# A change to a kernel

A Trainium2 kernel in raw Bass. Each change is traced through the code before it is run; then its result is given, and at the end why.

## The inputs

The reference program's inputs, by name, type and shape:

~~~text
x: float32 [4, 512, 512]
itok_BxS_13_99985: int32 [4, 512]
ctx_2048: float32 [4, 512, 512]
g_xattn: float32 [1]
g_ffn: float32 [1]
L0_ffn_gate_weight: float32 [64, 512]
L0_ffn_Wg: float32 [64, 352, 512]
L0_ffn_Wu: float32 [64, 352, 512]
L0_ffn_Wd: float32 [64, 512, 352]
L0_ffn_Sg: float32 [704, 512]
L0_ffn_Su: float32 [704, 512]
L0_ffn_Sd: float32 [512, 704]
~~~

## The kernel

This version passes the check below. Parts that the changes do not touch are left out, as marked.

~~~python
from contextlib import ExitStack
import concourse.bass as bass
from concourse import mybir
P = 128
ALU = mybir.AluOpType
ACT = mybir.ActivationFunctionType
F32 = mybir.dt.float32
F32R = mybir.dt.float32r
BF16 = mybir.dt.bfloat16
I32 = mybir.dt.int32
U32 = mybir.dt.uint32
X = mybir.AxisListType.X
T, H = 2048, 512
KH = H // P
NTOK = T // P
XE, XF = 4, 512
PER_EXPERT = 25000 // XE
NT = NTOK + XE - 1
E, M = 64, 352
MT = [P, P, M - 2 * P]
CAP = 192
HC = CAP // 2
TOPK, NG, TOPG = 6, 8, 3
GS = E // NG
MS = 704
MST = [P] * 4 + [96] * 2
MSO = [P * min(i, 4) + 96 * max(i - 4, 0) for i in range(6)]
EPS = 1e-5
RW = H + E + 1
FLOOR = -87.3365
BIG = 1e30
SKIP = 2 * T
NOSLOT = 32768
GROUP = 2
NGRP = NTOK // GROUP
GN = GROUP * P
WGU, WD = KH * 2 * M, 3 * H
WE = WGU + WD
SGU, SD = KH * 2 * MS, 6 * H
WX = XE * KH * XF
def at_least(engine, sem, value):
    if not isinstance(value, int) or value > 0:
        engine.wait_ge(sem, value)
def build(nc, x, tid, ctxT, g_x, g_f, gateT, wgu, wdA, wdB, sgu, sdA, sdB, out):
    x1_rows = nc.dram_tensor("x1_rows", [T, 2 * H], F32).ap()
    slots = nc.dram_tensor("slots", [E * CAP, RW], F32).ap()
    last_rows = nc.dram_tensor("last_rows", [E, H], F32).ap()
    ctx = ExitStack()
    with ctx:
        def sem(name):
            return ctx.enter_context(nc.semaphore(name))
        base = (nc.sbuf_base + 63) // 64 * 64
        top = [base]
        def sb(name, shape, dt, at=None):
            size = 1
            for d in shape[1:]:
                size *= d
            size *= 2 if dt == BF16 else 4
            size = (size + 31) // 32 * 32
            offset = top[0] if at is None else at
            t = nc.alloc_sbuf_tensor_at(name, shape, dt, offset=offset)
            if at is None:
                top[0] += size
            return t, offset, offset + size
        def keep(name, shape, dt):
            return sb(name, shape, dt)[0]
        ident = keep("ident", [P, P], F32)
        before = keep("before", [P, P], BF16)
# ... lines 69 to 88 left out
        def region(start):
            at = [start]
            def alloc(name, shape, dt):
                t, _, end = sb(name, shape, dt, at=at[0])
                at[0] = end
                return t
            return alloc
# ... lines 96 to 102 left out
        st6 = a("st6", [P, 2, 6], F32)
# ... lines 104 to 107 left out
        mvA = a("mvA", [P, 2, 2], F32)
# ... lines 109 to 150 left out
        b_ = region(xs_at + 4 * NTOK * RW)
# ... lines 152 to 159 left out
        EW = E + 2
        r_at = [raw_at]
        def ra(name, shape, dt, at=None):
            t, off, end = sb(name, shape, dt, at=r_at[0] if at is None else at)
            if at is None:
                r_at[0] = end
            return t, off
# ... lines 167 to 170 left out
        z4, z4_at = ra("z4", [P, NTOK, EW], F32)
        z5, z5_at = ra("z5", [P, NTOK, EW], F32)
        z7, z7_at = ra("z7", [P, NTOK, EW], F32)
        mask, _ = ra("mask", [P, NTOK, E], BF16)
        pre, _ = ra("pre", [P, NTOK + 1, E], BF16)
        g13r, _ = ra("g13r", [P, NTOK, NG + 5], F32)
        assert r_at[0] <= raw_end
        c_ = region(xs_at)
        xg = c_("xg", [HC, 2, 2, RW], F32)
        xT = c_("xT", [P, 2, 2, KH, CAP], F32R)
        c_ = region(hTg_at)
        actC = c_("actC", [P, 2, 2, 3, CAP], F32R)
        suC = c_("suC", [P, 3, CAP], F32)
        acC = c_("acC", [P, 3, CAP], F32)
        ot = c_("ot", [HC, 2, 2, H], F32)
        wcol = c_("wcol", [HC, 2, 2], F32)
        tokc = c_("tokc", [HC, 2, 2], U32)
        lastS = c_("lastS", [E, H], F32)
        fb = sb("fb", [P, NTOK, H], F32, at=xs_at)[0]
        print("SBUF", top[0], scratch)
        PS = ctx.enter_context(nc.psum_tensor("PS", [P, 8, H], F32))
        s_tid, s_gates, s_gatew = sem("tid_loaded"), sem("gates_loaded"), sem("gatew_loaded")
        s_wx = [sem(f"wx_loaded{e}") for e in range(XE)]
# ... lines 194 to 209 left out
        s_bn1, s_ag1, s_bn2, s_ag2 = sem("stats1"), sem("aggregate1"), sem("stats2"), sem("aggregate2")
# ... lines 211 to 221 left out
        s_tg2, s_ghi, s_glo = sem("h_group_turned"), sem("hTg_hi"), sem("hTg_lo")
        s_gu, s_suB, s_acB = sem("gateup_done"), sem("siluB_ready"), sem("actB_product")
        s_bhi, s_blo, s_dn = sem("actB_hi"), sem("actB_lo"), sem("downB_done")
        s_res = sem("shared_added")
        s_st = [sem(f"out_stored{i}") for i in range(2)]
        s_raw = [sem(f"expert_weights_loaded{i}") for i in range(2)]
        s_xg = [sem(f"expert_rows_loaded{i}") for i in range(2)]
        s_whi, s_wlo = sem("w_hi"), sem("w_lo")
        s_tx, s_xhi, s_xlo = sem("x_turned"), sem("xT_hi"), sem("xT_lo")
        s_cgu, s_csu, s_cac = sem("expert_gateup_done"), sem("expert_silu"), sem("expert_product")
        s_ahi, s_alo, s_cd = sem("expert_act_hi"), sem("expert_act_lo"), sem("expert_down_done")
        s_ot, s_wc = sem("expert_out_ready"), sem("slot_weights_ready")
        s_add = sem("rows_added")
        s_last = [sem(f"last_row_stored{i}") for i in range(2)]
        s_ll, s_f, s_fe, s_fa = sem("last_rows_loaded"), sem("over_done"), sem("over_copied"), sem("over_added")
        SH_CHUNKS = [(k * 2 * MS, 2 * MS, P) for k in range(KH)] + \
                    [(SGU + i * H, H, MST[i]) for i in range(6)]
        W_CHUNKS = [(k * 2 * M, 2 * M, P) for k in range(KH)] + \
                   [(WGU + i * H, H, MT[i]) for i in range(3)]
        x1_tiled = x1_rows.rearrange("(i p) h -> p i h", p=P)
        out_tiled = out.rearrange("(i p) h -> p i h", p=P)
        def w_part(par, part, lo, n, rows_=P):
            o = par * 2 * WE + (part * WGU + lo if lo < WGU else 2 * WGU + part * WD + lo - WGU)
            return parts[0:rows_, o:o + n]
        def sh_part(part, lo, n, rows_=P):
            o = part * (SGU + SD) + lo
            return parts[0:rows_, o:o + n]
        def wait_apart(engine, sem_, value):
            at_least(engine, sem_, value)
            if not isinstance(value, int):
                engine.sem_inc(s_apart, 1)
        CBANK = (6, 7, 2)
        block = ctx.enter_context(nc.Block())
        @block.sync
        def _(sp):
            sp.dma_start(tidi[:, :], tid).then_inc(s_tid, 16)
            for e in range(XE):
                sp.dma_start(raw[:, e * KH * XF:(e + 1) * KH * XF], ctxT[e]).then_inc(s_wx[e], 16)
            sp.dma_start(gates[:, 0:1], g_x.broadcast_to([P, 1])).then_inc(s_gates, 16)
            sp.dma_start(gates[:, 1:2], g_f.broadcast_to([P, 1])).then_inc(s_gates, 16)
            sp.dma_start(gate_w[:, :, :], gateT).then_inc(s_gatew, 16)
# ... lines 263 to 277 left out
            def b2_load(g, gp):
                if not (isinstance(g, int) and g < 2):
                    wait_apart(sp, s_st[gp], (g - gp) * 8)
                src = x1_rows[bass.ds(g * GN, GN), :].rearrange("(q p) h -> p q h", p=P)
                sp.dma_start(xrow[:, gp, :, :], src).then_inc(s_xr[gp], 16)
            def b2_store(g, gp):
                wait_apart(sp, s_res, GROUP * (g + 1))
                dst = out[bass.ds(g * GN, GN), :].rearrange("(q p) h -> p q h", p=P)
                sp.dma_start(dst, xrow[:, gp, :, 0:H]).then_inc(s_st[gp], 16)
# ... lines 287 to 292 left out
            def load_w(e, par):
                wait_apart(sp, s_wlo, 7 * (e - 1) if not isinstance(e, int) or e > 1 else 0)
                o = par * WE
                sp.dma_start(raw[:, o:o + WGU], wgu[bass.ds(e, 1)].rearrange("o p n -> (o p) n")).then_inc(s_raw[par], 16)
                sp.dma_start(raw[:, o + WGU:o + WGU + 2 * H], wdA[bass.ds(e, 1)].rearrange("o p n -> (o p) n")).then_inc(s_raw[par], 16)
                sp.dma_start(raw[0:MT[2], o + WGU + 2 * H:o + WE], wdB[bass.ds(e, 1)].rearrange("o p n -> (o p) n")).then_inc(s_raw[par], 16)
            def load_x(e, par):
                if not isinstance(e, int) or e > 1:
                    wait_apart(sp, s_tx, e - 1)
                    wait_apart(sp, s_wc, 2 * (e - 1))
                src = slots[bass.ds(e * CAP, CAP), :].rearrange("(c p) w -> p c w", p=HC)
                sp.dma_start(xg[:, par, :, :], src).then_inc(s_xg[par], 16)
# ... lines 305 to 320 left out
        def _(pool):
# ... lines 322 to 347 left out
            pool.wait_ge(s_list, 1)
            def rstdA(j):
                pool.wait_ge(s_var, j + 1)
                if j >= 2:
                    pool.wait_ge(s_hn, j - 1)
                pool.tensor_tensor(rsA[:, j % 2:j % 2 + 1], veA[:, j % 2:j % 2 + 1],
                                   minus_half[:, 0:1], ALU.pow).then_inc(s_rstd, 1)
            def gather(j):
                if j >= 2:
                    pool.wait_ge(s_x[j % 2], 16 * (j // 2))
                pool.indirect_dma_start(xs[:, j, :], None, x,
                                        bass.IndirectOffsetOnAxis(ap=list_g[:, j:j + 1], axis=0),
                                        bounds_check=T - 1, oob_is_err=False).then_inc(s_x[j % 2], 16)
            def rstd2(j):
                pool.wait_ge(s_var2, j + 1)
                if j >= 2:
                    pool.wait_ge(s_h2, j - 1)
                pool.tensor_tensor(rs2[:, j % 2:j % 2 + 1], ve2[:, j % 2:j % 2 + 1],
                                   minus_half[:, 0:1], ALU.pow).then_inc(s_rstd2, 1)
            def scatter(j):
                pool.wait_ge(s_h2, j + 1)
                pool.indirect_dma_start(x1_rows, bass.IndirectOffsetOnAxis(ap=list_s[:, j:j + 1], axis=0),
                                        yrow[:, j % 2, :], None, bounds_check=T - 1,
                                        oob_is_err=False).then_inc(s_x1s[j % 2], 16)
            AHEAD = 4
            for j in range(AHEAD):
                gather(j)
            rstdA(0)
            rstdA(1)
            for j in range(NT):
                if j + AHEAD < NT:
                    gather(j + AHEAD)
                if j + 2 < NT:
                    rstdA(j + 2)
                if j >= 1:
                    rstd2(j - 1)
                if j >= 2:
                    scatter(j - 2)
            scatter(NT - 2)
            rstd2(NT - 1)
            scatter(NT - 1)
            pool.wait_ge(s_x1s[0], 16 * ((NT + 1) // 2))
            pool.tensor_copy(rows[:, :, RW - 1:RW], tok_id[:, :].unsqueeze(2)).then_inc(s_row, 1)
# ... lines 391 to 395 left out
            for i in range(NTOK):
                for k in range(TOPK):
                    pool.indirect_dma_start(slots, bass.IndirectOffsetOnAxis(ap=slot_of[:, i, k:k + 1], axis=0),
                                            rows[:, i, :], None, bounds_check=E * CAP - 1,
                                            oob_is_err=False).then_inc(s_disp, 16)
            pool.wait_ge(s_st[0], 16 * NGRP // 2)
            pool.wait_ge(s_st[1], 16 * NGRP // 2)
            def add_rows(e, par):
                pool.wait_ge(s_wc, 2 * (e + 1))
                at_least(pool, s_add, 32 * e)
                for c in range(2):
                    wait_apart(pool, s_ot, 2 * e + c + 1)
                    pool.indirect_dma_start(out, bass.IndirectOffsetOnAxis(ap=tokc[:, par, c:c + 1], axis=0),
                                            ot[:, par, c, :], None, bounds_check=T - 1, oob_is_err=False,
                                            compute_op=ALU.add).then_inc(s_add, 16)
            add_rows(0, 0)
            add_rows(1, 1)
# ... lines 413 to 415 left out
            for r in range(4):
# ... lines 417 to 419 left out
                pool.dma_start(out_tiled[:, 4 * r:4 * r + 4, :], fb[:, 4 * r:4 * r + 4, :],
                               accum_op=ALU.add).then_inc(s_fa, 16)
            pool.wait_ge(s_fa, 64)
        @block.scalar
        def _(act):
# ... lines 425 to 430 left out
            def hi1(j, p):
                act.wait_ge(s_t1, j + 1)
                at_least(act, s_mm1, j - 1 if not isinstance(j, int) or j > 1 else 0)
                nc.scalar.activation(hT[:, p, 0].rearrange("p k n -> p (k n)"), PS[:, 0, :], ACT.Copy).then_inc(s_h1hi, 1)
            def stepA(j, p, more):
                act.wait_ge(s_mm1, j + 1)
                if not isinstance(j, int) or j > 1:
                    act.wait_ge(s_ac, j - 1)
                nc.scalar.activation(suA[:, p, :], PS[:, 2 + p, :], ACT.Silu).then_inc(s_su, 1)
                if more:
                    hi1(j + 1, 1 - p)
                act.wait_ge(s_t2, j + 1)
                if not isinstance(j, int) or j > 1:
                    act.wait_ge(s_mm2, j - 1)
                nc.scalar.activation(aT[:, p, 0].rearrange("p k n -> p (k n)"), PS[:, 1, :], ACT.Copy).then_inc(s_h2hi, 1)
# ... lines 446 to 467 left out
            def hiB(g, gp):
                for q in range(GROUP):
                    act.wait_ge(s_tg2, GROUP * g + q + 1)
                    if not isinstance(g, int) or g > 1:
                        act.wait_ge(s_gu, 6 * (g - 1))
                    elif g == 0:
                        act.wait_ge(s_lg, 4)
                    nc.scalar.activation(hTg[:, gp, 0, :, q * P:(q + 1) * P],
                                         PS[:, q, :].rearrange("p (k n) -> p k n", k=KH), ACT.Copy).then_inc(s_ghi, 1)
            def stepB(g, gp, more):
                for m in range(6):
                    n = 6 * g + m
                    r = MST[m]
                    act.wait_ge(s_gu, n + 1)
                    if not isinstance(g, int) or n > 1:
                        act.wait_ge(s_acB, n - 1)
                    nc.scalar.activation(suB[0:r, m % 2, :], PS[0:r, 2 + m % 2, 0:GN], ACT.Silu).then_inc(s_suB, 1)
                    act.wait_ge(s_acB, n + 1)
                    if not isinstance(g, int) or g > 0:
                        act.wait_ge(s_dn, GROUP * g)
                    nc.scalar.activation(actB[0:r, 0, m, :], acB[0:r, m % 2, :], ACT.Copy).then_inc(s_bhi, 1)
                if more:
                    hiB(g + 1, 1 - gp)
            def over_copy(c):
                act.wait_ge(s_ovT, c + 1)
                nc.scalar.activation(over_wT[:, 4 * c:4 * c + 4, :].rearrange("e i t -> e (i t)"),
                                     PS[0:E, 6 + c % 2, :], ACT.Copy).then_inc(s_ovTc, 1)
            hiB(0, 0)
            act.wait_ge(s_d, 1)
# ... lines 497 to 506 left out
            def hi_w(e, par, k):
                lo, n, r = W_CHUNKS[k]
                nc.scalar.activation(w_part(par, 0, lo, n, r), raw[0:r, par * WE + lo:par * WE + lo + n], ACT.Copy).then_inc(s_whi, 1)
            def wait_w(e, par):
                act.wait_ge(s_raw[par], (e - par) * 24 + 48)
                if not isinstance(e, int) or e > 1:
                    act.wait_ge(s_cd, 2 * (e - 1))
            def hi_x(e, par):
                act.wait_ge(s_tx, e + 1)
                if not isinstance(e, int) or e > 1:
                    act.wait_ge(s_cgu, 3 * (e - 1))
                for b_ in range(2):
                    nc.scalar.activation(xT[:, par, 0, 2 * b_:2 * b_ + 2, :].rearrange("p k n -> p (k n)"),
                                         PS[:, b_, 0:2 * CAP], ACT.Copy).then_inc(s_xhi, 1)
            def stepC(e, par, more):
                if more:
                    wait_w(e + 1, 1 - par)
                    hi_w(e + 1, 1 - par, 0)
                for m in range(3):
                    r = MT[m]
                    act.wait_ge(s_cgu, 3 * e + m + 1)
                    at_least(act, s_cac, 3 * e + m - 2 if not isinstance(e, int) or e > 0 else 0)
                    nc.scalar.activation(suC[0:r, m, :], PS[0:r, CBANK[m], 0:CAP], ACT.Silu).then_inc(s_csu, 1)
                    act.wait_ge(s_cac, 3 * e + m + 1)
                    if not isinstance(e, int) or e > 1:
                        act.wait_ge(s_cd, 2 * (e - 1))
                    nc.scalar.activation(actC[0:r, par, 0, m, :], acC[0:r, m, :], ACT.Copy).then_inc(s_ahi, 1)
                    if more:
                        for k in ((1, 2), (3, 4), (5, 6))[m]:
                            hi_w(e + 1, 1 - par, k)
                if more:
                    hi_x(e + 1, 1 - par)
                act.wait_ge(s_wc, 2 * (e + 1))
                if not isinstance(e, int) or e > 1:
                    act.wait_ge(s_add, 32 * (e - 1))
                    act.wait_ge(s_last[par], (e - par) * 8)
                for c in range(2):
                    act.wait_ge(s_cd, 2 * e + c + 1)
                    nc.scalar.activation(ot[:, par, c, :], PS[0:HC, 4 + c, :], ACT.Copy,
                                         scale=wcol[:, par, c:c + 1]).then_inc(s_ot, 1)
                act.wait_ge(s_ot, 2 * (e + 1))
                act.dma_start(last_rows[bass.ds(e, 1), :], ot[HC - 1:HC, par, 1, :]).then_inc(s_last[par], 16)
# ... lines 549 to 563 left out
            for i in range(NTOK):
                act.wait_ge(s_f, i + 1)
                nc.scalar.activation(fb[:, i, :], PS[:, i % 2, :], ACT.Copy).then_inc(s_fe, 1)
        @block.vector
        def _(dve):
            v = nc.vector
            count = [0]
            def link(ins):
                count[0] += 1
                ins.then_inc(v_a, 1)
                dve.wait_ge(v_a, count[0])
# ... lines 575 to 636 left out
            def bn1(j, p):
                dve.wait_ge(s_x[p], (j - p) * 8 + 16)
                v.bn_stats(st6[:, p, :], xs[:, bass.ds(j, 1), :].rearrange("p o h -> p (o h)")).then_inc(s_bn1, 1)
            def ve1(j, p):
                dve.wait_ge(s_ag1, j + 1)
                if not isinstance(j, int) or j > 1:
                    dve.wait_ge(s_rstd, j - 1)
                v.tensor_scalar(veA[:, p:p + 1], mvA[:, p, 1:2], EPS, None, ALU.add).then_inc(s_var, 1)
            def bn2(j, p):
                dve.wait_ge(s_x1, j + 1)
                v.bn_stats(st2[:, p, :], yrow[:, p, 0:H]).then_inc(s_bn2, 1)
            def var2(j, p):
                dve.wait_ge(s_ag2, j + 1)
                if not isinstance(j, int) or j > 1:
                    dve.wait_ge(s_rstd2, j - 1)
                v.tensor_scalar(ve2[:, p:p + 1], mv2[:, p, 1:2], EPS, None, ALU.add).then_inc(s_var2, 1)
            def norm2(j, p):
                dve.wait_ge(s_rstd2, j + 1)
                v.tensor_scalar(yrow[:, p, H:2 * H], yrow[:, p, 0:H], mv2[:, p, 0:1], rs2[:, p:p + 1],
                                ALU.subtract, ALU.mult).then_inc(s_h2, 1)
            def norm(j, p):
                dve.wait_ge(s_rstd, j + 1)
                if not isinstance(j, int) or j > 1:
                    dve.wait_ge(s_t1, j - 1)
                v.tensor_scalar(hn[:, p, :], xs[:, bass.ds(j, 1), :].rearrange("p o h -> p (o h)"),
                                mvA[:, p, 0:1], rsA[:, p:p + 1], ALU.subtract, ALU.mult).then_inc(s_hn, 1)
            def lo1(j, p):
                dve.wait_ge(s_h1hi, j + 1)
                v.tensor_tensor(hT[:, p, 1].rearrange("p k n -> p (k n)"), PS[:, 0, :],
                                hT[:, p, 0].rearrange("p k n -> p (k n)").bitcast(F32), ALU.subtract).then_inc(s_h1lo, 1)
            def product(j, p):
                dve.wait_ge(s_su, j + 1)
                if not isinstance(j, int) or j > 1:
                    dve.wait_ge(s_t2, j - 1)
                v.tensor_tensor(acA[:, p, :], PS[:, 2 + p, :], suA[:, p, :], ALU.mult).then_inc(s_ac, 1)
            def lo2(j, p):
                dve.wait_ge(s_h2hi, j + 1)
                v.tensor_tensor(aT[:, p, 1].rearrange("p k n -> p (k n)"), PS[:, 1, :],
                                aT[:, p, 0].rearrange("p k n -> p (k n)").bitcast(F32), ALU.subtract).then_inc(s_h2lo, 1)
            def resid(j, p):
                dve.wait_ge(s_mm2, j + 1)
                if not isinstance(j, int) or j > 1:
                    dve.wait_ge(s_x1s[p], (j - p) * 8)
                row = xs[:, bass.ds(j, 1), :].rearrange("p o h -> p (o h)")
                v.scalar_tensor_tensor(yrow[:, p, 0:H], PS[:, 4 + p, :], tg[:, 0:1], row, ALU.mult, ALU.add).then_inc(s_x1, 1)
            for j in range(2):
                bn1(j, j)
                dve.wait_ge(s_bn1, j + 1)
                v.bn_aggr(mvA[:, j, :], st6[:, j, :]).then_inc(s_ag1, 1)
                ve1(j, j)
            norm(0, 0)
            lo1(0, 0)
            def stepA(j, p, more, more2):
                q = 1 - p
                back = not isinstance(j, int) or j > 0
                back2 = not isinstance(j, int) or j > 1
                if more:
                    norm(j + 1, q)
                product(j, p)
                if back2:
                    norm2(j - 2, p)
                if more:
                    lo1(j + 1, q)
                if more2:
                    bn1(j + 2, p)
                if back:
                    resid(j - 1, q)
                    if more2:
                        dve.wait_ge(s_bn1, j + 3)
                    bn2(j - 1, q)
                elif more2:
                    dve.wait_ge(s_bn1, j + 3)
                if more2:
                    v.bn_aggr(mvA[:, p, :], st6[:, p, :]).then_inc(s_ag1, 1)
                    if back:
                        dve.wait_ge(s_bn2, j)
                    ve1(j + 2, p)
                elif back:
                    dve.wait_ge(s_bn2, j)
                if back:
                    v.bn_aggr(mv2[:, q, :], st2[:, q, :]).then_inc(s_ag2, 1)
                lo2(j, p)
                if back:
                    var2(j - 1, q)
            stepA(0, 0, True, True)
            stepA(1, 1, True, True)
            stepA(2, 0, True, True)
            with dve.Fori(0, (NT - 5) // 2) as it:
                stepA(2 * it + 3, 1, True, True)
                stepA(2 * it + 4, 0, True, True)
            stepA(NT - 2, 1, True, False)
            stepA(NT - 1, 0, False, False)
            norm2(NT - 2, 1)
            resid(NT - 1, 0)
            bn2(NT - 1, 0)
            dve.wait_ge(s_bn2, NT)
            v.bn_aggr(mv2[:, 0, :], st2[:, 0, :]).then_inc(s_ag2, 1)
            var2(NT - 1, 0)
            norm2(NT - 1, 0)
            for n_, (lo, n, r) in enumerate(SH_CHUNKS):
                dve.wait_ge(s_shhi, n_ + 1)
                v.tensor_tensor(sh_part(1, lo, n, r), raw[0:r, lo:lo + n],
                                sh_part(0, lo, n, r).bitcast(F32), ALU.subtract).then_inc(s_shlo, 1)
            for c in range(5):
                if c < 4:
# ... lines 742 to 750 left out
            def rlink(ins):
                rcount[0] += 1
                ins.then_inc(v_r, 1)
                dve.wait_ge(v_r, rcount[0])
            def by_tile(t, n=E):
                return t[:, :].unsqueeze(2).broadcast_to([P, NTOK, n])
            def by_expert(t):
                return t[:, :].unsqueeze(1).broadcast_to([P, NTOK, E])
            def each(op, *a_):
                for i in range(NTOK):
                    ins = op(i)
                rlink(ins)
            def r0():
                dve.wait_ge(s_lgc, 4)
                rlink(v.tensor_reduce(mx[:, :], logits[:, :, :], X, ALU.max))
                v.tensor_tensor(z0[:, :, 0:E], logits[:, :, :], by_tile(mx), ALU.subtract).then_inc(s_d, 1)
                dve.wait_ge(s_d, 1)
                v.memset(z4[:, :, E:EW], BIG)
                v.memset(g13[:, :, NG:NG + 5], BIG)
                rlink(v.tensor_scalar(z3[:, :, 0:E], z0[:, :, 0:E], FLOOR, None, ALU.max))
                rlink(v.tensor_reduce(g13[:, :, 0:NG], z3[:, :, 0:E].rearrange("p i (g s) -> p i g s", g=NG), X, ALU.max))
            def r1():
                each(lambda i: v.max(g8[:, i, :], g13[:, i, :]))
                each(lambda i: v.match_replace(g13r[:, i, :], g8[:, i, :], g13[:, i, :], -BIG))
                rlink(v.tensor_scalar(pen[:, :, :], g13r[:, :, 0:NG], -BIG, BIG, ALU.is_equal, ALU.mult))
                rlink(v.tensor_scalar(g8[:, :, :], pen[:, :, :], FLOOR, None, ALU.add))
                rlink(v.tensor_tensor(z4[:, :, 0:E].rearrange("p i (g s) -> p i g s", g=NG),
                                      z3[:, :, 0:E].rearrange("p i (g s) -> p i g s", g=NG),
                                      g8[:, :, :].unsqueeze(3).broadcast_to([P, NTOK, NG, GS]), ALU.min))
            def r2():
                each(lambda i: v.max(key8[:, i, :], z4[:, i, :]))
                each(lambda i: v.match_replace(z5[:, i, :], key8[:, i, :], z4[:, i, :], -BIG))
                v.memset(pre[:, 0, :], 0.0)
                rlink(v.tensor_scalar(mask[:, :, :], z5[:, :, 0:E], -BIG, None, ALU.is_equal))
            def r3():
                for i in range(NTOK):
                    rlink(v.tensor_tensor(pre[:, i + 1, :], pre[:, i, :], mask[:, i, :], ALU.add))
                v.memset(sm[:, :], 0.0).then_inc(s_pre, 1)
            def r4():
                dve.wait_ge(s_exp, 1)
                dve.wait_ge(s_pre, 1)
                rlink(v.tensor_reduce(sm[:, :], z1[:, :, 0:E], X, ALU.add))
                rlink(v.reciprocal(rc[:, :], sm[:, :]))
                rlink(v.tensor_tensor(z2[:, :, 0:E], z1[:, :, 0:E], by_tile(rc), ALU.mult))
                dve.wait_ge(s_cnt, 1)
                v.tensor_scalar(cm1[:, :], PS[:, 6, 0:E], -1.0, None, ALU.add).then_inc(s_cm1, 1)
# ... lines 797 to 812 left out
            def r6():
                rlink(v.tensor_tensor(z4[:, :, 0:E], mask[:, :, :], z0[:, :, 0:E], ALU.subtract))
                v.tensor_tensor(over_w[:, :, :], z4[:, :, 0:E], z2[:, :, 0:E], ALU.mult).then_inc(s_over, 1)
            pieces = [r0, r1, r2, r3, r4, r5, r6]
            def loB(g, gp):
                for q in range(GROUP):
                    dve.wait_ge(s_ghi, GROUP * g + q + 1)
                    v.tensor_tensor(hTg[:, gp, 1, :, q * P:(q + 1) * P], PS[:, q, :].rearrange("p (k n) -> p k n", k=KH),
                                    hTg[:, gp, 0, :, q * P:(q + 1) * P].bitcast(F32), ALU.subtract).then_inc(s_glo, 1)
            def residB(g, gp):
                for q in range(GROUP):
                    dve.wait_ge(s_dn, GROUP * g + q + 1)
                    v.scalar_tensor_tensor(xrow[:, gp, q, 0:H], PS[:, 4 + q, :], tg[:, 1:2], xrow[:, gp, q, 0:H],
                                           ALU.mult, ALU.add).then_inc(s_res, 1)
            def stepB(g, gp, more, routing=()):
                for m in range(6):
                    n, r = 6 * g + m, MST[m]
                    dve.wait_ge(s_suB, n + 1)
                    if not isinstance(g, int) or n > 1:
                        dve.wait_ge(s_bhi, n - 1)
                    v.tensor_tensor(acB[0:r, m % 2, :], PS[0:r, 2 + m % 2, GN:2 * GN], suB[0:r, m % 2, :], ALU.mult).then_inc(s_acB, 1)
                    dve.wait_ge(s_bhi, n + 1)
                    v.tensor_tensor(actB[0:r, 1, m, :], acB[0:r, m % 2, :], actB[0:r, 0, m, :].bitcast(F32),
# ... lines 836 to 849 left out
            stepB(NGRP - 1, 1, False)
            def lo_w(e, par, k):
                lo, n, r = W_CHUNKS[k]
                dve.wait_ge(s_whi, 7 * e + k + 1)
                v.tensor_tensor(w_part(par, 1, lo, n, r), raw[0:r, par * WE + lo:par * WE + lo + n],
                                w_part(par, 0, lo, n, r).bitcast(F32), ALU.subtract).then_inc(s_wlo, 1)
            def lo_x(e, par):
                for b_ in range(2):
                    dve.wait_ge(s_xhi, 2 * e + b_ + 1)
                    v.tensor_tensor(xT[:, par, 1, 2 * b_:2 * b_ + 2, :].rearrange("p k n -> p (k n)"), PS[:, b_, 0:2 * CAP],
                                    xT[:, par, 0, 2 * b_:2 * b_ + 2, :].rearrange("p k n -> p (k n)").bitcast(F32),
                                    ALU.subtract).then_inc(s_xlo, 1)
            def weights_of(e, par):
                dve.wait_ge(s_xg[par], (e - par) * 8 + 16)
                if not isinstance(e, int) or e > 1:
                    dve.wait_ge(s_add, 32 * (e - 1))
                    dve.wait_ge(s_ot, 2 * (e - 1))
                v.tensor_scalar(wcol[:, par, :], xg[:, par, :, bass.ds(e + H, 1)].rearrange("p c o -> p (c o)"),
                                tg[0:HC, 1:2], None, ALU.mult).then_inc(s_wc, 1)
                v.tensor_tensor(tokc[:, par, :], xg[:, par, :, RW - 1], last_skip[:, :], ALU.add).then_inc(s_wc, 1)
            def stepC(e, par, more):
                weights_of(e, par)
                for m in range(3):
                    r = MT[m]
                    dve.wait_ge(s_csu, 3 * e + m + 1)
                    if not isinstance(e, int) or e > 0:
                        dve.wait_ge(s_ahi, 3 * e + m - 2)
                    v.tensor_tensor(acC[0:r, m, :], PS[0:r, CBANK[m], CAP:2 * CAP], suC[0:r, m, :], ALU.mult).then_inc(s_cac, 1)
                    dve.wait_ge(s_ahi, 3 * e + m + 1)
                    v.tensor_tensor(actC[0:r, par, 1, m, :], acC[0:r, m, :], actC[0:r, par, 0, m, :].bitcast(F32),
                                    ALU.subtract).then_inc(s_alo, 1)
                    if more:
                        for k in ((0, 1), (2,), (3,))[m]:
                            lo_w(e + 1, 1 - par, k)
                if more:
                    lo_x(e + 1, 1 - par)
                    for k in range(KH, 7):
                        lo_w(e + 1, 1 - par, k)
            for k in range(KH):
                lo_w(0, 0, k)
            lo_x(0, 0)
            residB(NGRP - 1, 1)
# ... lines 892 to 901 left out
        def _(pe):
            mm = nc.tensor.matmul
            def split_product(dst, terms):
                for n, (ah, al, bh, bl) in enumerate(terms):
                    mm(dst, ah, bh, start=(n == 0), stop=False)
                    mm(dst, ah, bl, start=False, stop=False)
                    last = mm(dst, al, bh, start=False, stop=(n == len(terms) - 1))
                return last
# ... lines 910 to 912 left out
            mm(PS[:, 6, 0:64], ones[:, :], preA[:, :, 0:NTOK], start=False, stop=True)
            mm(PS[:, 6, 64:64 + XE], ones[:, :], preA[:, :, NTOK], start=True, stop=True).then_inc(s_cntA, 1)
            pe.wait_ge(s_place, 1)
            for i in range(NTOK):
                last = mm(PS[:, 7, 0:3 * NT], at_row[:, i, :], at_tile[:, i, :, :].rearrange("p c j -> p (c j)"),
                          start=(i == 0), stop=(i == NTOK - 1))
            last.then_inc(s_lmm, 1)
            def turn1(j, p):
                pe.wait_ge(s_hn, j + 1)
                if not isinstance(j, int) or j > 0:
                    pe.wait_ge(s_h1lo, j)
                for k in range(KH):
                    last = nc.tensor.transpose(PS[:, 0, k * P:(k + 1) * P], hn[:, p, k * P:(k + 1) * P], ident[:, :])
                last.then_inc(s_t1, 1)
            def weights_at(w0):
                return [(parts[:, bass.ds(w0 + k * XF, XF)], parts[:, bass.ds(w0 + (half + k * XF), XF)]) for k in range(KH)]
            def first(j, p):
                w0 = nc.tensor.value_load(tile_w[0:1, bass.ds(j, 1)], min_val=0, max_val=(XE - 1) * KH * XF)
                pe.wait_ge(s_h1lo, j + 1)
                if not isinstance(j, int) or j > 1:
                    pe.wait_ge(s_ac, j - 1)
                split_product(PS[:, 2 + p, :], [(hT[:, p, 0, k, :], hT[:, p, 1, k, :], wh, wl)
                                                for k, (wh, wl) in enumerate(weights_at(w0))]).then_inc(s_mm1, 1)
            def second(j, p):
                w0 = nc.tensor.value_load(tile_w[0:1, bass.ds(j, 1)], min_val=0, max_val=(XE - 1) * KH * XF)
                pe.wait_ge(s_h2lo, j + 1)
                if not isinstance(j, int) or j > 1:
                    pe.wait_ge(s_x1, j - 1)
                split_product(PS[:, 4 + p, :], [(aT[:, p, 0, k, :], aT[:, p, 1, k, :], wh, wl)
                                                for k, (wh, wl) in enumerate(weights_at(w0))]).then_inc(s_mm2, 1)
            def turn2(j, p):
                pe.wait_ge(s_ac, j + 1)
                if not isinstance(j, int) or j > 0:
                    pe.wait_ge(s_h2lo, j)
                for k in range(KH):
                    last = nc.tensor.transpose(PS[:, 1, k * P:(k + 1) * P], acA[:, p, k * P:(k + 1) * P], ident[:, :])
                last.then_inc(s_t2, 1)
            def stepA(j, p, more):
                first(j, p)
                if more:
                    turn1(j + 1, 1 - p)
                if not isinstance(j, int) or j > 0:
                    second(j - 1, 1 - p)
                turn2(j, p)
# ... lines 957 to 971 left out
            def turnB(c):
                pe.wait_ge(s_hl[c], 16)
                for k in range(KH):
                    if c > 0:
                        pe.wait_ge(s_hTf, KH * (c - 1) + k + 1)
                    for n in range(4):
                        last = nc.tensor.transpose(PS[:, k, n * P:(n + 1) * P], rows[:, 4 * c + n, k * P:(k + 1) * P], ident[:, :])
                    last.then_inc(s_tB, 1)
            def logit(c):
                if c > 1:
                    pe.wait_ge(s_lgT, c - 1)
                for k in range(KH):
                    pe.wait_ge(s_hTf, KH * c + k + 1)
                    last = mm(PS[0:E, 4 + c % 2, :], gate_w[:, k, :], hTf[:, c % 2, k, :], start=(k == 0), stop=(k == KH - 1))
                last.then_inc(s_lg, 1)
            def turn_logits(c):
                pe.wait_ge(s_lgT, c + 1)
                if c > 1:
                    pe.wait_ge(s_lgc, c - 1)
                for n in range(4):
                    last = nc.tensor.transpose(PS[:, 6 + c % 2, n * E:(n + 1) * E], lgT[:, c % 2, n * P:(n + 1) * P], ident[0:E, 0:E])
                last.then_inc(s_lgb, 1)
# ... lines 994 to 1001 left out
            def turn_group(g, gp):
                for q in range(GROUP):
                    if q == 0:
                        pe.wait_ge(s_xr[gp], (g - gp) * 8 + 16)
                    if isinstance(g, int) and g == 0:
                        pe.wait_ge(s_hTf, 4 * KH)
                    else:
                        pe.wait_ge(s_glo, GROUP * g + q - 1)
                    for k in range(KH):
                        last = nc.tensor.transpose(PS[:, q, k * P:(k + 1) * P], xrow[:, gp, q, H + k * P:H + (k + 1) * P], ident[:, :])
                    last.then_inc(s_tg2, 1)
            def gate_up(g, gp, m):
                n, r = 6 * g + m, MST[m]
                if not isinstance(g, int) or n > 1:
                    pe.wait_ge(s_acB, n - 1)
                for u in range(2):
                    terms = []
                    for k in range(KH):
                        lo = k * 2 * MS + u * MS + MSO[m]
                        terms.append((sh_part(0, lo, r), sh_part(1, lo, r), hTg[:, gp, 0, k, :], hTg[:, gp, 1, k, :]))
                    last = split_product(PS[0:r, 2 + m % 2, u * GN:(u + 1) * GN], terms)
                last.then_inc(s_gu, 1)
            def down(g, gp):
                def part(q, ms):
                    for m in ms:
                        r = MST[m]
                        lo = SGU + m * H
                        for pa, pb in ((0, 0), (0, 1), (1, 0)):
                            last = mm(PS[:, 4 + q, :], actB[0:r, pa, m, q * P:(q + 1) * P], sh_part(pb, lo, H, r),
                                      start=(m == 0 and pa == pb), stop=(m == 5 and pa == 1))
                    return last
# ... lines 1033 to 1040 left out
            def ranks():
                pe.wait_ge(s_pre, 1)
                pe.wait_ge(s_lgc, 4)
                mm(PS[:, 6, 0:E], ones[:, :], pre[:, NTOK, :], start=True, stop=True).then_inc(s_cnt, 1)
                pe.wait_ge(s_cm1, 1)
                for b_ in range(2):
                    dst = PS[:, 6 + b_, :]
                    mm(dst, before[:, :], mask[:, 8 * b_:8 * b_ + 8, :].rearrange("p i e -> p (i e)"), start=True, stop=False)
                    last = mm(dst, ones[:, :], pre[:, 8 * b_:8 * b_ + 8, :].rearrange("p i e -> p (i e)"), start=False, stop=True)
                last.then_inc(s_pos, 1)
            def turn_over():
                pe.wait_ge(s_over, 1)
                for c in range(4):
                    if c >= 2:
                        pe.wait_ge(s_ovTc, c - 1)
                    for n in range(4):
                        last = nc.tensor.transpose(PS[0:E, 6 + c % 2, n * P:(n + 1) * P], over_w[:, 4 * c + n, :], ident[:, :])
                    last.then_inc(s_ovT, 1)
            def turn_x(e, par):
                pe.wait_ge(s_xg[par], (e - par) * 8 + 16)
                if not isinstance(e, int) or e > 0:
                    pe.wait_ge(s_xlo, 2 * e)
                else:
                    pe.wait_ge(s_glo, GROUP * NGRP)
                for k in range(KH):
                    for c in range(2):
                        o = (k % 2) * CAP + c * HC
                        last = nc.tensor.transpose(PS[:, k // 2, o:o + HC], xg[:, par, c, k * P:(k + 1) * P], ident[0:HC, 0:HC])
                last.then_inc(s_tx, 1)
            def stepB(g, gp, more):
                for m in range(6):
                    gate_up(g, gp, m)
                if more:
                    turn_group(g + 1, 1 - gp)
                else:
                    turn_x(0, 0)
                down(g, gp)
# ... lines 1078 to 1092 left out
            pe.wait_ge(s_glo, GROUP * (NGRP - 1))
            stepB(NGRP - 2, 0, True)
            pe.wait_ge(s_glo, GROUP * NGRP)
            stepB(NGRP - 1, 1, False)
            def stepC(e, par, more):
                pe.wait_ge(s_xlo, 2 * (e + 1))
                pe.wait_ge(s_wlo, 7 * e + KH)
                for m in range(3):
                    r = MT[m]
                    if not isinstance(e, int) or e > 0:
                        pe.wait_ge(s_cac, 3 * e + m - 2)
                    for u in range(2):
                        terms = []
                        for k in range(KH):
                            lo = k * 2 * M + u * M + m * P
                            terms.append((w_part(par, 0, lo, r), w_part(par, 1, lo, r), xT[:, par, 0, k, :], xT[:, par, 1, k, :]))
                        last = split_product(PS[0:r, CBANK[m], u * CAP:(u + 1) * CAP], terms)
                    last.then_inc(s_cgu, 1)
                if more:
                    turn_x(e + 1, 1 - par)
                pe.wait_ge(s_wlo, 7 * (e + 1))
                if not isinstance(e, int) or e > 0:
                    pe.wait_ge(s_ot, 2 * e)
                else:
                    pe.wait_ge(s_res, NTOK)
                def part(c, ms):
                    for m in ms:
                        r = MT[m]
                        for pa, pb in ((0, 0), (0, 1), (1, 0)):
                            last = mm(PS[0:HC, 4 + c, :], actC[0:r, par, pa, m, c * HC:(c + 1) * HC],
                                      w_part(par, pb, WGU + m * H, H, r), start=(m == 0 and pa == pb), stop=(m == 2 and pa == 1))
                    return last
                pe.wait_ge(s_alo, 3 * e + 2)
                for c in range(2):
                    part(c, range(2))
                pe.wait_ge(s_alo, 3 * e + 3)
                for c in range(2):
                    part(c, [2]).then_inc(s_cd, 1)
# ... lines 1131 to 1140 left out
            pe.wait_ge(s_ovTc, 4)
            pe.wait_ge(s_cac, 3 * E)
            for i in range(NTOK):
                if i >= 2:
                    pe.wait_ge(s_fe, i - 1)
                mm(PS[:, i % 2, :], over_wT[:, i, :], lastS[:, :], start=True, stop=True).then_inc(s_f, 1)
_OUTS = [((4, 512, 512), "float32")]
def kernel(x, itok_BxS_13_99985, ctx_2048, g_xattn, g_ffn, L0_ffn_gate_weight, L0_ffn_Wg, L0_ffn_Wu,
# ... lines 1149 to 1152 left out
    def turned(w):
        w = np.asarray(w)
        n = w.ndim
        w = w.reshape(w.shape[:-1] + (w.shape[-1] // P, P))
        return np.moveaxis(np.moveaxis(w, -1, n - 2), -1, n - 1)
    def inner_tiles(w, whole):
        w = np.swapaxes(np.asarray(w), -1, -2)
        head = w[..., :whole * P, :].reshape(w.shape[:-2] + (whole, P, H))
        return np.moveaxis(head, -3, -2).reshape(w.shape[:-2] + (P, whole * H)), w[..., whole * P:, :]
# ... lines 1162 to 1177 left out
    args = [nc.dram_tensor(k, a.shape, mybir.dt.from_np(a.dtype), kind="ExternalInput").ap() for k, a in arrays.items()]
    out = nc.dram_tensor("out", (T, H), F32, kind="ExternalOutput").ap()
# ... lines 1180 to 1183 left out
~~~

## The check

Each version is built for the chip and then run in the instruction-level simulator with its race detector on. The run must end, and the outputs must be finite and agree with the reference within bounds. A version can fail by a data race, a semaphore race, a deadlock, NaN or inf, wrong values, a read of memory that it has not written, or a refusal by the build. The simulator fills memory that was never written with NaN and refuses most reads of bytes that still belong to an earlier tile.

## Change 1, to the kernel above

~~~diff
--- before.py
+++ after.py
@@ -177,11 +177,13 @@
         assert r_at[0] <= raw_end
         c_ = region(xs_at)
         xg = c_("xg", [HC, 2, 2, RW], F32)
-        xT = c_("xT", [P, 2, 2, KH, CAP], F32R)
+        xT = c_("xT", [P, 2, KH, 2, CAP], F32R)
+        suC = c_("suC", [P, 3, CAP], F32)
+        acC = c_("acC", [P, 3, CAP], F32)
+        guC = c_("guC", [P, 3, 2, CAP], F32)
         c_ = region(hTg_at)
         actC = c_("actC", [P, 2, 2, 3, CAP], F32R)
-        suC = c_("suC", [P, 3, CAP], F32)
-        acC = c_("acC", [P, 3, CAP], F32)
+        xlC = c_("xlC", [P, 3, 2, CAP], F32)
         ot = c_("ot", [HC, 2, 2, H], F32)
         wcol = c_("wcol", [HC, 2, 2], F32)
         tokc = c_("tokc", [HC, 2, 2], U32)
@@ -228,6 +230,7 @@
         s_xg = [sem(f"expert_rows_loaded{i}") for i in range(2)]
         s_whi, s_wlo = sem("w_hi"), sem("w_lo")
         s_tx, s_xhi, s_xlo = sem("x_turned"), sem("xT_hi"), sem("xT_lo")
+        s_cxl, s_cxlc, s_cg = sem("x_lo_part_done"), sem("x_lo_part_copied"), sem("expert_gateup_summed")
         s_cgu, s_csu, s_cac = sem("expert_gateup_done"), sem("expert_silu"), sem("expert_product")
         s_ahi, s_alo, s_cd = sem("expert_act_hi"), sem("expert_act_lo"), sem("expert_down_done")
         s_ot, s_wc = sem("expert_out_ready"), sem("slot_weights_ready")
@@ -250,7 +253,9 @@
             at_least(engine, sem_, value)
             if not isinstance(value, int):
                 engine.sem_inc(s_apart, 1)
-        CBANK = (6, 7, 2)
+        def cbank(par, m):
+            b0 = (6, 2)[(3 * par + m) % 2]
+            return slice(b0, b0 + 2)
         block = ctx.enter_context(nc.Block())
         @block.sync
         def _(sp):
@@ -369,16 +374,17 @@
                 pool.indirect_dma_start(x1_rows, bass.IndirectOffsetOnAxis(ap=list_s[:, j:j + 1], axis=0),
                                         yrow[:, j % 2, :], None, bounds_check=T - 1,
                                         oob_is_err=False).then_inc(s_x1s[j % 2], 16)
-            AHEAD = 4
+            AHEAD = 5
             for j in range(AHEAD):
                 gather(j)
             rstdA(0)
             rstdA(1)
+            rstdA(2)
             for j in range(NT):
                 if j + AHEAD < NT:
                     gather(j + AHEAD)
-                if j + 2 < NT:
-                    rstdA(j + 2)
+                if j + 3 < NT:
+                    rstdA(j + 3)
                 if j >= 1:
                     rstd2(j - 1)
                 if j >= 2:
@@ -516,17 +522,20 @@
                 if not isinstance(e, int) or e > 1:
                     act.wait_ge(s_cgu, 3 * (e - 1))
                 for b_ in range(2):
-                    nc.scalar.activation(xT[:, par, 0, 2 * b_:2 * b_ + 2, :].rearrange("p k n -> p (k n)"),
-                                         PS[:, b_, 0:2 * CAP], ACT.Copy).then_inc(s_xhi, 1)
+                    nc.scalar.activation(xT[:, par, 2 * b_:2 * b_ + 2, 0, :],
+                                         PS[:, b_, 0:2 * CAP].rearrange("p (k n) -> p k n", k=2), ACT.Copy).then_inc(s_xhi, 1)
             def stepC(e, par, more):
                 if more:
                     wait_w(e + 1, 1 - par)
                     hi_w(e + 1, 1 - par, 0)
                 for m in range(3):
                     r = MT[m]
-                    act.wait_ge(s_cgu, 3 * e + m + 1)
+                    act.wait_ge(s_cxl, 3 * e + m + 1)
+                    at_least(act, s_cg, 3 * e + m - 2 if not isinstance(e, int) or e > 0 else 0)
+                    nc.scalar.activation(xlC[0:r, m, :, :], PS[0:r, cbank(par, m), CAP:2 * CAP], ACT.Copy).then_inc(s_cxlc, 1)
+                    act.wait_ge(s_cg, 3 * e + m + 1)
                     at_least(act, s_cac, 3 * e + m - 2 if not isinstance(e, int) or e > 0 else 0)
-                    nc.scalar.activation(suC[0:r, m, :], PS[0:r, CBANK[m], 0:CAP], ACT.Silu).then_inc(s_csu, 1)
+                    nc.scalar.activation(suC[0:r, m, :], guC[0:r, m, 0, :], ACT.Silu).then_inc(s_csu, 1)
                     act.wait_ge(s_cac, 3 * e + m + 1)
                     if not isinstance(e, int) or e > 1:
                         act.wait_ge(s_cd, 2 * (e - 1))
@@ -679,38 +688,40 @@
                     dve.wait_ge(s_x1s[p], (j - p) * 8)
                 row = xs[:, bass.ds(j, 1), :].rearrange("p o h -> p (o h)")
                 v.scalar_tensor_tensor(yrow[:, p, 0:H], PS[:, 4 + p, :], tg[:, 0:1], row, ALU.mult, ALU.add).then_inc(s_x1, 1)
-            for j in range(2):
-                bn1(j, j)
+            for j in range(3):
+                bn1(j, j % 2)
                 dve.wait_ge(s_bn1, j + 1)
-                v.bn_aggr(mvA[:, j, :], st6[:, j, :]).then_inc(s_ag1, 1)
-                ve1(j, j)
-            norm(0, 0)
-            lo1(0, 0)
-            def stepA(j, p, more, more2):
+                v.bn_aggr(mvA[:, j % 2, :], st6[:, j % 2, :]).then_inc(s_ag1, 1)
+                ve1(j, j % 2)
+                if j < 2:
+                    norm(j, j)
+                if j == 0:
+                    lo1(0, 0)
+            def stepA(j, p, more, more2, more3):
                 q = 1 - p
                 back = not isinstance(j, int) or j > 0
                 back2 = not isinstance(j, int) or j > 1
-                if more:
-                    norm(j + 1, q)
                 product(j, p)
-                if back2:
-                    norm2(j - 2, p)
                 if more:
                     lo1(j + 1, q)
                 if more2:
-                    bn1(j + 2, p)
+                    norm(j + 2, p)
+                if back2:
+                    norm2(j - 2, p)
+                if more3:
+                    bn1(j + 3, q)
                 if back:
                     resid(j - 1, q)
-                    if more2:
-                        dve.wait_ge(s_bn1, j + 3)
+                    if more3:
+                        dve.wait_ge(s_bn1, j + 4)
                     bn2(j - 1, q)
-                elif more2:
-                    dve.wait_ge(s_bn1, j + 3)
-                if more2:
-                    v.bn_aggr(mvA[:, p, :], st6[:, p, :]).then_inc(s_ag1, 1)
+                elif more3:
+                    dve.wait_ge(s_bn1, j + 4)
+                if more3:
+                    v.bn_aggr(mvA[:, q, :], st6[:, q, :]).then_inc(s_ag1, 1)
                     if back:
                         dve.wait_ge(s_bn2, j)
-                    ve1(j + 2, p)
+                    ve1(j + 3, q)
                 elif back:
                     dve.wait_ge(s_bn2, j)
                 if back:
@@ -718,14 +729,14 @@
                 lo2(j, p)
                 if back:
                     var2(j - 1, q)
-            stepA(0, 0, True, True)
-            stepA(1, 1, True, True)
-            stepA(2, 0, True, True)
-            with dve.Fori(0, (NT - 5) // 2) as it:
-                stepA(2 * it + 3, 1, True, True)
-                stepA(2 * it + 4, 0, True, True)
-            stepA(NT - 2, 1, True, False)
-            stepA(NT - 1, 0, False, False)
+            for j in range(4):
+                stepA(j, j % 2, True, True, True)
+            with dve.Fori(0, (NT - 7) // 2) as it:
+                for p in range(2):
+                    stepA(2 * it + 4 + p, p, True, True, True)
+            stepA(NT - 3, 0, True, True, False)
+            stepA(NT - 2, 1, True, False, False)
+            stepA(NT - 1, 0, False, False, False)
             norm2(NT - 2, 1)
             resid(NT - 1, 0)
             bn2(NT - 1, 0)
@@ -856,8 +867,9 @@
             def lo_x(e, par):
                 for b_ in range(2):
                     dve.wait_ge(s_xhi, 2 * e + b_ + 1)
-                    v.tensor_tensor(xT[:, par, 1, 2 * b_:2 * b_ + 2, :].rearrange("p k n -> p (k n)"), PS[:, b_, 0:2 * CAP],
-                                    xT[:, par, 0, 2 * b_:2 * b_ + 2, :].rearrange("p k n -> p (k n)").bitcast(F32),
+                    v.tensor_tensor(xT[:, par, 2 * b_:2 * b_ + 2, 1, :],
+                                    PS[:, b_, 0:2 * CAP].rearrange("p (k n) -> p k n", k=2),
+                                    xT[:, par, 2 * b_:2 * b_ + 2, 0, :].bitcast(F32),
                                     ALU.subtract).then_inc(s_xlo, 1)
             def weights_of(e, par):
                 dve.wait_ge(s_xg[par], (e - par) * 8 + 16)
@@ -871,15 +883,23 @@
                 weights_of(e, par)
                 for m in range(3):
                     r = MT[m]
+                    dve.wait_ge(s_cgu, 3 * e + m + 1)
+                    dve.wait_ge(s_cxlc, 3 * e + m + 1)
+                    if not isinstance(e, int) or e > 0:
+                        dve.wait_ge(s_cac, 3 * e + m - 2)
+                    v.tensor_tensor(guC[0:r, m, :, :], PS[0:r, cbank(par, m), 0:CAP], xlC[0:r, m, :, :],
+                                    ALU.add).then_inc(s_cg, 1)
+                    if more and m < 2:
+                        lo_w(e + 1, 1 - par, m)
                     dve.wait_ge(s_csu, 3 * e + m + 1)
                     if not isinstance(e, int) or e > 0:
                         dve.wait_ge(s_ahi, 3 * e + m - 2)
-                    v.tensor_tensor(acC[0:r, m, :], PS[0:r, CBANK[m], CAP:2 * CAP], suC[0:r, m, :], ALU.mult).then_inc(s_cac, 1)
+                    v.tensor_tensor(acC[0:r, m, :], guC[0:r, m, 1, :], suC[0:r, m, :], ALU.mult).then_inc(s_cac, 1)
                     dve.wait_ge(s_ahi, 3 * e + m + 1)
                     v.tensor_tensor(actC[0:r, par, 1, m, :], acC[0:r, m, :], actC[0:r, par, 0, m, :].bitcast(F32),
                                     ALU.subtract).then_inc(s_alo, 1)
                     if more:
-                        for k in ((0, 1), (2,), (3,))[m]:
+                        for k in ((), (2,), (3,))[m]:
                             lo_w(e + 1, 1 - par, k)
                 if more:
                     lo_x(e + 1, 1 - par)
@@ -1099,14 +1119,20 @@
                 pe.wait_ge(s_wlo, 7 * e + KH)
                 for m in range(3):
                     r = MT[m]
-                    if not isinstance(e, int) or e > 0:
-                        pe.wait_ge(s_cac, 3 * e + m - 2)
+                    if not isinstance(e, int) or e > 0 or m > 1:
+                        pe.wait_ge(s_cg, 3 * e + m - 1)
+                    b0 = cbank(par, m).start
                     for u in range(2):
-                        terms = []
                         for k in range(KH):
                             lo = k * 2 * M + u * M + m * P
-                            terms.append((w_part(par, 0, lo, r), w_part(par, 1, lo, r), xT[:, par, 0, k, :], xT[:, par, 1, k, :]))
-                        last = split_product(PS[0:r, CBANK[m], u * CAP:(u + 1) * CAP], terms)
+                            last = mm(PS[0:r, b0 + u, 0:2 * CAP], w_part(par, 0, lo, r),
+                                      xT[:, par, k, :, :].rearrange("p t n -> p (t n)"), start=(k == 0), stop=False)
+                    last.then_inc(s_cxl, 1)
+                    for u in range(2):
+                        for k in range(KH):
+                            lo = k * 2 * M + u * M + m * P
+                            last = mm(PS[0:r, b0 + u, 0:CAP], w_part(par, 1, lo, r), xT[:, par, k, 0, :],
+                                      start=False, stop=(k == KH - 1))
                     last.then_inc(s_cgu, 1)
                 if more:
                     turn_x(e + 1, 1 - par)
~~~

### Trace

1. Hunks in order.
- Allocation: `xT` becomes [P,2,KH,2,CAP]; `suC`, `acC` and the new `guC` move to the `xs_at` region; the new `xlC` joins the `hTg_at` region.
- New semaphores `s_cxl`, `s_cxlc`, `s_cg`.
- `cbank(par, m)` replaces `CBANK`: bank pairs 6-7 and 2-3 alternate.
- Pool: `AHEAD` 4 to 5; `rstdA` runs three ahead.
- ACT: `hi_x` in the new layout; `stepC` copies `PS[..., cbank, CAP:2*CAP]` into `xlC`; Silu reads `guC`.
- DVE phase A: `bn1`/`ve1` three ahead, `norm` two ahead, new loop bounds.
- DVE: `lo_x` in the new layout; `stepC` adds the sum into `guC`.
- PE `stepC`: high weights against hi and lo of x at once, then `s_cxl`, then low weights, then `s_cgu`.

2. Space. `xg` is 2·2·577·4 = 9232 B, padded to 9248. `xT` is 12288, `suC` and `acC` 2304 each, `guC` 4608. The total of 30752 is below 4·16·577 = 36928, where `b_` starts. The `hTg_at` region loses 4608 B and gains 4608 B.

3. Gathers. `gather(j)` waits `s_x[j%2] >= 16*(j//2)`, so each parity has one DMA in flight. With `AHEAD = 5`, gather 4 waits for gathers 0 and 2 (32), issued earlier. `bn1(j+3, q)` waits (j+3−q)·8+16; for j=0 that is 32 on `s_x[1]`, gathers 1 and 3. Gather 5 is issued only after `s_x[1] >= 32`, as the same rule gave before. With NT = 19, the last is `bn1(18,0)` in stepA(15), needing 160 from ten even gathers.

4. DVE prologue. j=0: bn1, aggr, ve1(0), norm(0) (waits `s_rstd>=1`), lo1(0). j=1: the same with norm(1) and without lo1. j=2: `bn1(2,0)` overwrites `st6[:,0]`, last read by aggr(0), which `ve1(0)` waited on through `s_ag1>=1`. Does aggr(2) overwrite `mvA[:,0]` while norm(0) reads it? `lo1(0,0)` waits `s_h1hi>=1`, which follows `s_t1>=1`, which follows `s_hn>=1`; that chain closes it. `ve1(2,0)` waits `s_rstd>=1` before rewriting `veA`. Pool's rstdA(2) waits `s_var>=3` and `s_hn>=1`, both given in the prologue.

5. Steady stepA(j). aggr(j+3) writes `mvA[:,q]`, read by norm(j+1), issued in stepA(j−1). Earlier in stepA(j), `lo1(j+1,q)` waits `s_h1hi>=j+2`, behind turn1(j+1) and `s_hn>=j+2`. `st6[:,q]` was read by aggr(j+1), covered by ve1(j+1). `norm(j+2,p)` waits `s_rstd>=j+3` and `s_t1>=j+1` for `hn[:,p]`. Counts: bn1(j+3) is number j+4, matching `s_bn1 >= j+4`.

6. Can Pool and DVE block each other? Pool trip j: rstdA(j+3) needs ve1(j+3), in DVE stepA(j), and norm(j+1). Then rstd2(j−1) needs var2(j−1), at the end of stepA(j). Then scatter(j−2) needs norm2(j−2), in stepA(j). DVE stepA(j) needs rstdA(j+2) (Pool trip j−1), rstd2(j−2) (trip j−1), and for `resid(j-1,q)` the scatter(j−3) (trip j−1). Every need points one trip back, so no cycle forms. The loop covers 0..3, then (19−7)//2 = 6 trips for 4..15, then 16 (p=0, norm(18)), 17, 18. PE `turn1(j+1)` needs norm(j+1), now earlier.

7. Layout of `xT`. `turn_x` puts chunk k at bank k//2, columns (k%2)·192. `hi_x` writes `xT[:,par,2b:2b+2,0,:]` from `"p (k n) -> p k n"`, which matches, and `lo_x` writes index 1. The moving operand `xT[:,par,k,:,:]` merges contiguous (t n) to 384 columns, inside one 512-column bank.

8. Bank reuse. Step n = 3e+m uses pair 6-7 for even n and 2-3 for odd n, since 3·par+m has the parity of n. PE waits `s_cg >= n−1`, the DVE sum of step n−2, which itself waited `s_cxlc >= n−1`; both readers of the pair are done. For n=1, bank 3 is new to phase C; its last phase B reader is the `acB` product, whose completion PE reaches through `down`, and those waits are in lines left out. Values: columns 0:CAP collect Wh·xh + Wl·xh, and columns CAP:2CAP hold Wh·xl, so the sum has the three original terms.

9. SBUF hazards in phase C. `xlC[m]` is rewritten after `s_cg >= n−2` (sum n−3 done). `guC[m]` is rewritten after `s_cac >= n−2`, whose product waited on the Silu. Order of `lo_w` on DVE: k=0 in m=0, k=1 in m=1, then 2, 3, then 4..6; seven increments. lo_w(e+1,1) comes in m=1 and needs hi_w k=1, which ACT issues at the end of m=0; lo_w(e+1,0) needs the first hi_w of ACT `stepC`. No cycle appears.

10. The new ACT copy against the second PE group, n=0, b0=6. PE issues eight matmuls into `PS[0:128, 6+u, 0:384]`, and the last has `.then_inc(s_cxl, 1)`. With no wait, PE goes on to `mm(PS[0:r, b0 + u, 0:CAP], w_part(par, 1, lo, r), ...)`, eight writes into banks 6 and 7. ACT waits only `act.wait_ge(s_cxl, 3 * e + m + 1)`; the `at_least` on `s_cg` is 0 for e=0. It then reads `PS[0:r, cbank(par, m), CAP:2 * CAP]`, banks 6 and 7, partitions 0..127. Does any line order the read against the second group? ACT does not wait on `s_cgu` before the copy (that wait was removed from ACT), and PE never waits on `s_cxlc`. For e=0 with `more`, ACT first runs `wait_w` and `hi_w`, which depend on `s_raw` and not on `s_cgu`. The columns are disjoint, 0:192 against 192:384, but the bank and quadrants are the same. The Trainium skill, "PSUM — Partial Sum Buffer", states that a TensorE write and a ScalarE read on one bank × quadrant collide even at disjoint columns, and that PSUM must be guarded by bank, not by address. The same pattern holds at n=100 (banks 6-7) and n=191 (banks 2-3, partitions 0..95). The pair is unordered in all 192 steps.

11. Remaining place. The DVE sum waits on both `s_cgu` and `s_cxlc`, so its PSUM read is ordered; it has one PSUM input, which is legal. The final wait `s_cac >= 3*E` covers both pairs.

12. Weighing. Phase A showed no race or cycle, space fits, and operands are legal. The one fault found is step 10: an ACT read of a PSUM bank pair with no ordering against PE writes to the same banks, present by construction on every schedule and first met at expert 0, m=0. The forecast is a PSUM bank conflict reported as a data race; a pass would need the detector to track PSUM by bytes only.

Verdict before the run: it fails with a data race (chance of passing: 17 in 100).

### Result

The version failed with a data race.

~~~text
PsumBankConflict: PSUM bank conflict (core 0): Activation READ(PS) and the earlier PE WRITE(PS) both use PSUM bank 6, partitions 0-31, and nothing orders them: the earlier instruction is PE instruction #2268 and engine Activation is only synchronized with PE instructions through #2264.
Prior Instruction I-5729 :  PE Matmult out=[dt.float32@PS_set+3072:[[4096, 128], [1, 192]]] in=[dt.float32r@xT_139_set+1152:[[3072, 128], [1, 192]], dt.float32r@parts_64_set+4928:[[17408, 128], [1, 128]]] start_tensor_calc=False stop_tensor_calc=True tile_size=(128, 128) tile_position=(0, 0) 
Current Instruction I-1486 : ACT Activation wait:S[x_lo_part_done]>=1 out=[dt.float32@xlC_144_set:[[1152, 128], [1, 384]]] in=[dt.float32@PS_set+3264:[[4096, 128], [512, 2], [1, 192]], 0, 1, 0] func=ActivationFunctionType.Copy  update:S[x_lo_part_copied]++1
~~~

## Trying a fix

Step 10 found it: ACT's copy, released by `s_cxl` (PE #2264), reads bank 6 from +3264 while low-weight matmul #2268 writes it at +3072. ACT must instead wait for `s_cgu`, counted after the second group; one line covers all 192 steps and leaves PE unstalled.

~~~diff
--- before.py
+++ after.py
@@ -531,5 +531,5 @@
                 for m in range(3):
                     r = MT[m]
-                    act.wait_ge(s_cxl, 3 * e + m + 1)
+                    act.wait_ge(s_cgu, 3 * e + m + 1)
                     at_least(act, s_cg, 3 * e + m - 2 if not isinstance(e, int) or e > 0 else 0)
                     nc.scalar.activation(xlC[0:r, m, :, :], PS[0:r, cbank(par, m), CAP:2 * CAP], ACT.Copy).then_inc(s_cxlc, 1)
~~~

`s_cgu` at 3e+m+1 puts both matmul groups before the copy; the DVE sum still follows the copy, and PE reuses the pair only after that sum, so no cycle forms. Space is unchanged, and `s_cxl` is left counted but unwaited. The remaining risk is a fault the first one hid, such as the first use of bank 3 behind left-out waits; the printed waits of phase C argue against one. Chance of passing: 88 in 100.

The patched version passed the check.

The run confirms that the ordered copy passes; the patched version was not run on a chip. The patch cures the fault and gives up the copy's overlap with the step's own second matmul group. "Leaves PE unstalled" holds only within the step: PE still waits for `s_cg`, whose sum follows the copy. No run tested the phase A hunks alone.

## Why change 1 failed

PSUM must be guarded by bank and quadrant, not by address, as the Trainium skill, "PSUM — Partial Sum Buffer", states. In the original kernel, ACT's read of `CBANK[m]` was protected by `act.wait_ge(s_cgu, 3 * e + m + 1)`. By that page, an overlap on a chip raises `PSUM_COLLISION` (status 1004) and the reader mostly gets wrong data; overlap is likely here, not run.

The trace in hindsight. Step 10 decided it, with the real cause and the very pair that the message names.

Step 8 rested on left-out lines twice: the waits around `down` for bank 3, which it flagged, and `par` following the parity of e, which comes from the unprinted `stepC` calls. In step 6, "Every need points one trip back" is too broad: the needs listed for DVE point to Pool's trip j-1, while the needs listed for Pool, norm(j+1) apart, point to the DVE step of the same number. No cycle follows from either.

The result settles the doubt in step 12: the detector does not track PSUM by bytes only. The patched version keeps the phase A reordering and the bank pairs and passes, which agrees with steps 3 to 8 in the simulator. The trace named no second fault, and no run showed one.

To carry over. When a semaphore increment in the middle of a matmul sequence releases another engine's read or write of PSUM, check whether later matmuls that nothing orders against that access write the same bank and quadrant; disjoint columns do not make the access safe.
